# A change to a kernel

A Trainium2 kernel in raw Bass. Each change is traced through the code before it is run; then its result is given, and at the end why.

## The inputs

The reference program's inputs, by name, type and shape:

~~~text
L0_attn_x: float32 [2, 4096, 256]
L0_attn_time_mix_k: float32 [256]
L0_attn_time_mix_v: float32 [256]
L0_attn_time_mix_r: float32 [256]
L0_attn_W_k: float32 [256, 256]
L0_attn_W_v: float32 [256, 256]
L0_attn_W_r: float32 [256, 256]
L0_attn_W_o: float32 [256, 256]
L0_attn_time_decay: float32 [256]
L0_attn_time_first: float32 [256]
L0_ffn_w1_w: float32 [1024, 256]
L0_ffn_w1_s: float32 [1024]
L0_ffn_w2_w: float32 [1024, 256]
L0_ffn_w2_s: float32 [1024]
L0_ffn_h1_w: float32 [1024, 1024]
L0_ffn_h1_s: float32 [1024]
L0_ffn_h2_w: float32 [1024, 1024]
L0_ffn_h2_s: float32 [1024]
L0_ffn_w3_w: float32 [256, 1024]
L0_ffn_w3_s: float32 [256]
~~~

## The kernel

This version passes the check below. Parts that the changes do not touch are left out, as marked.

~~~python
from contextlib import ExitStack
from types import SimpleNamespace
import numpy as np
from concourse import mybir
F32 = mybir.dt.float32
F32R = mybir.dt.float32r
BF16 = mybir.dt.bfloat16
U16 = mybir.dt.uint16
I32 = mybir.dt.int32
ALU = mybir.AluOpType
ACT = mybir.ActivationFunctionType
AX_X = mybir.AxisListType.X
P = 128
LN_EPS = 1e-5
WKV_EPS = 1e-9
WARM = (40, 8, 20, 12)
CLAMP = 30.0
LOWEST = float(np.finfo(np.float32).min)
RSQRT_SEED = 0x5F3759DF
NEWTON_STEPS = 3
def stand_alone(eng, spare, tile):
    if not isinstance(tile, int):
        eng.sem_inc(spare, 1)
class Tally:
    def __init__(self, ctx, nc, name, per, unit=1, ahead=1):
        self.sem = ctx.enter_context(nc.semaphore(name))
        self.per, self.unit, self.ahead = per, unit, ahead
    def start(self, eng):
        eng.sem_inc(self.sem, self.per * self.unit)
    def wait(self, eng, tile, k=None):
        k = self.per if k is None else k
        eng.wait_ge(self.sem, tile * (self.per * self.unit) + (self.ahead * self.per + k) * self.unit)
    def add(self, instruction):
        instruction.then_inc(self.sem, self.unit)
        return instruction
class Chain:
    def __init__(self, ctx, nc, name, per=0):
        self.sem = ctx.enter_context(nc.semaphore(name))
        self.per, self.n = per, 0
    def link(self, instruction):
        instruction.then_inc(self.sem, 1)
        self.n += 1
    def wait(self, eng, tile):
        eng.wait_ge(self.sem, tile * self.per + self.n)
    def end_tile(self):
        assert self.n == self.per, (self.n, self.per)
        self.n = 0
def build(nc, x, vectors, w_mix, w_ffn, s3, out):
    n_seq, T, D = x.shape
    DC = D // P
    H = 1024
    HC = H // P
    TILE = 512
    SEG = TILE // n_seq
    HALVES = SEG // P
    NB = TILE // P
    NT = T // SEG
    SW = DC * TILE
    W12, HH, W3 = DC * H, HC * H, HC * D
# ... lines 60 to 62 left out
    with ExitStack() as ctx:
        def sb(name, shape, dt=F32):
            return ctx.enter_context(nc.sbuf_tensor(name, shape, dt))
        def overlay(name, shape, dt):
            with nc.sbuf_tensor(name, shape, dt) as t:
                return t
        def tally(name, per, unit=1, ahead=1):
            return Tally(ctx, nc, name, per, unit, ahead)
        NW = 2 * W12 + 2 * HH + W3
        w_raw = overlay("w_raw", [P, NW], F32)
        w_rnd = sb("w_rnd", [P, NW], F32R)
        wm = sb("wm", [P, 4, DC, D])
        x_in = sb("x_in", [P, NB, D])
# ... lines 76 to 78 left out
        mix_v = sb("mix_v", [P, DC, TILE])
# ... lines 80 to 85 left out
        x1_next = sb("x1_next", [P, NB, D])
        x1 = sb("x1", [P, NB, D])
        norm_first = overlay("norm_first", [P, NB * D], F32)
# ... lines 89 to 94 left out
        s3_row = sb("s3_row", [P, D])
        ident = sb("ident", [P, P])
        carry_x = sb("carry_x", [P, DC, n_seq, 1])
        carry_p = sb("carry_p", [P, DC, n_seq, 1])
        carry_q = sb("carry_q", [P, DC, n_seq, 1])
        stats = sb("stats", [P, NB, 6])
        moments = sb("moments", [P, NB, 2])
        var = sb("var", [P, NB])
        shifted = sb("shifted", [P, NB], I32)
        rstd = sb("rstd", [P, NB])
        newton = sb("newton", [P, 2, NB])
        low_sums = sb("low_sums", [P, NW // W12])
        low_max = sb("low_max", [1, 1])
        ones = sb("ones", [P, 1])
        general = sb("general", [1, 1], I32)
        F = [ctx.enter_context(nc.psum_tensor(f"ffn{i}", [P, 512], F32)) for i in range(4)]
        A = [ctx.enter_context(nc.psum_tensor(f"att{i}", [P, 512], F32)) for i in range(4)]
        PAIRS = [(F[2], F[3]), (F[0], F[1]), (A[0], A[1]), (A[2], A[3])]
        KVR_BANK = [2, 3, 0, 1, 2, 3]
        tmk, tmv, tmr, decay, first = (vec[:, DC * j:DC * (j + 1)] for j in range(5))
        s1, s2, sh1, sh2 = (vec[:, 5 * DC + HC * j:5 * DC + HC * (j + 1)] for j in range(4))
        norm_ch = norm[:].rearrange("p (c t) -> p c t", c=DC)
        out_tok = mix_v[:].rearrange("p c t -> p (c t)").rearrange("p (b d) -> p b d", b=NB)
        def by_seq(ap):
            return ap.rearrange("p c (n t) -> p c n t", n=n_seq)
        def by_block(ap):
            return ap.rearrange("p (b d) -> p b d", b=NB)
        now, before = seq[:, :, :, 1:], seq[:, :, :, 0:SEG]
        def ffn_weights(w):
            a = 0
            parts = []
            for n, c in ((W12, DC), (W12, DC), (HH, HC), (HH, HC), (W3, HC)):
                parts.append(w[:, a:a + n].rearrange("p (c o) -> p c o", c=c))
                a += n
            return parts
        ld_const = ctx.enter_context(nc.semaphore("ld_const"))
        ld_first = [ctx.enter_context(nc.semaphore(f"ld_first{n}")) for n in range(n_seq)]
        LOADS = [W12, W12, HH // 2, HH // 2, HH // 2, HH // 2, W3]
        ld_w = [ctx.enter_context(nc.semaphore(f"ld_w{k}")) for k in range(len(LOADS))]
        setup_pool = ctx.enter_context(nc.semaphore("setup_pool"))
        setup_dve = ctx.enter_context(nc.semaphore("setup_dve"))
        setup_ident = ctx.enter_context(nc.semaphore("setup_ident"))
        spare = ctx.enter_context(nc.semaphore("spare"))
        flag_sum = ctx.enter_context(nc.semaphore("flag_sum"))
        flag_set = ctx.enter_context(nc.semaphore("flag_set"))
        low_done = ctx.enter_context(nc.semaphore("low_done"))
        flag_max = ctx.enter_context(nc.semaphore("flag_max"))
        rounded_w1, rounded_w2, rounded_h1, rounded_h2_3 = (ctx.enter_context(nc.semaphore(n)) for n in (
            "rounded_w1", "rounded_w2", "rounded_h1", "rounded_h2_3"))
        def tallies(prefix, **per):
            return {name: tally(prefix + name, k, ahead=0 if prefix else 1) for name, k in per.items()}
        def mixing(prefix, n_seqs, links_dve=0, links_pool=0):
            blocks = n_seqs * HALVES
            return dict(
                pe=tallies(prefix, pe_xT=DC, pe_kvr=3 * DC, pe_wo=n_seqs, pe_x2T=DC),
                act=tallies(prefix, act_x=4, act_kvr=3 * DC, act_exp=5, act_x2=DC),
                dve=tallies(prefix, dve_seed1=1, dve_seed2=1, dve_norm1=blocks, dve_norm2=blocks, dve_mix=3 * DC, dve_pre=4,
                            dve_q=1, dve_y=1, dve_x1=n_seqs, dve_x2=DC),
                pool=tallies(prefix, pool_rs1=1, pool_rs2=1, pool_num=1, pool_x1=1),
                chains=dict(dve_chain=Chain(ctx, nc, prefix + "dve_chain", links_dve),
                            pool_chain=Chain(ctx, nc, prefix + "pool_chain", links_pool)))
        def span(m, first_seq, n_seqs, banks, tok):
            names = {k: v for group in m.values() for k, v in group.items()}
            return SimpleNamespace(
                seqs=slice(first_seq, first_seq + n_seqs), pairs=range(first_seq, first_seq + n_seqs),
                blocks=range(first_seq * HALVES, (first_seq + n_seqs) * HALVES),
                cols=slice(first_seq * SEG, (first_seq + n_seqs) * SEG), banks=banks, tok=by_block(tok[:]), **names)
        in_first, in_loop = mixing("first_", 1), mixing("", n_seq, 41, 2 * (4 * NEWTON_STEPS - 1) + 2)
        FIRST = [span(in_first, n, 1, (A, F)[n], norm_first) for n in range(n_seq)]
        WHOLE = span(in_loop, 0, n_seq, A, norm)
        def hand_over(eng, name):
            for first, whole in zip(in_first[name].values(), in_loop[name].values()):
                first.wait(eng, n_seq - 1)
                eng.sem_inc(whole.sem, 2 * whole.per)
            chain = in_loop["chains"].get(name + "_chain")
            if chain:
                eng.sem_inc(chain.sem, chain.per)
        pe_a, pe_b, pe_h1, pe_h2, pe_w3 = (tally(n, k) for n, k in (("pe_a", HC), ("pe_b", HC), ("pe_h1", HC), ("pe_h2", HC), ("pe_w3", 2)))
        act_silu, act_hi, act_hi1, act_h1, act_hi2, act_h2 = (tally(n, HC) for n in ("act_silu", "act_hi", "act_hi1", "act_h1", "act_hi2", "act_h2"))
# ... lines 174 to 180 left out
        def _(sp):
            st_out.start(sp)
            def load_x(t):
                WHOLE.dve_x1.wait(sp, t - 1)
                for n in range(n_seq):
                    ld_x.add(sp.dma_start(x_in[:, HALVES * n:HALVES * (n + 1), :], x_tiles[n, t]))
            def store(i):
                for j in range(2):
                    pool_out.wait(sp, i, j + 1)
                    st_out.add(sp.dma_start(out_tiles[j, i], out_tok[:, HALVES * j:HALVES * (j + 1), :]))
            for n in range(n_seq):
                sp.dma_start(x_in[:, HALVES * n:HALVES * (n + 1), :], x_tiles[n, 0]).then_inc(ld_first[n], 16)
            sp.dma_start(vec[:], vectors).then_inc(ld_const, 16)
            sp.dma_start(wm[:], w_mix).then_inc(ld_const, 16)
            sp.dma_start(s3_row[:], s3.broadcast_to([P, D])).then_inc(ld_const, 16)
            a = 0
            for n, loaded in zip(LOADS, ld_w):
                sp.dma_start(w_raw[:, a:a + n], w_ffn[:, a:a + n]).then_inc(loaded, 16)
                a += n
            for n in range(n_seq):
                sp.wait_ge(ld_first[n], 16)
            sp.sem_inc(ld_x.sem, 2 * 16 * n_seq)
            with sp.Fori(0, NT - 1) as i:
                load_x(i + 1)
                store(i)
            store(NT - 1)
            st_out.wait(sp, NT - 1)
        @block.tensor
        def _(pe):
            for t in (pe_a, pe_b, pe_h1, pe_h2, pe_w3):
                t.start(pe)
            def keep_warm(n):
                for _ in range(n):
                    pe.matmul(F[3][:, 0:P], ident[:], ident[:], start=True, stop=True)
            def transposed(s, bank, b, c):
                return pe.transpose(bank[:, b * P:(b + 1) * P], s.tok[:, b, c * P:(c + 1) * P], ident[:])
            def transpose_x(s, t):
                s.dve_norm1.wait(pe, t)
                for c in range(DC):
                    for b in s.blocks:
                        mm = transposed(s, s.banks[c], b, c)
                    s.pe_xT.add(mm)
            def project(s, t):
                for j in range(3 * DC):
                    which, e = divmod(j, DC)
                    src = (mix_k, mix_v, mix_r)[which]
                    s.dve_mix.wait(pe, t, (which + 1) * DC)
                    if j >= 4:
                        s.act_kvr.wait(pe, t, j - 3)
                    for c in range(DC):
                        mm = pe.matmul(s.banks[KVR_BANK[j]][:, s.cols], wm[:, which, c, e * P:(e + 1) * P], src[:, c, s.cols],
                                       start=(c == 0), stop=(c == DC - 1))
                    s.pe_kvr.add(mm)
            def project_out(s, t):
                s.dve_y.wait(pe, t)
                for b in s.blocks:
                    for c in range(DC):
                        mm = pe.matmul(s.banks[b // 2][:, (b % 2) * D:(b % 2 + 1) * D], v_sb[:, c, b * P:(b + 1) * P],
                                       wm[:, 3, c, :], start=(c == 0), stop=(c == DC - 1))
                    if b % 2:
                        s.pe_wo.add(mm)
            def transpose_x2(s, t):
                s.dve_norm2.wait(pe, t)
                for c in range(DC):
                    for b in s.blocks:
                        mm = transposed(s, s.banks[2 + c], b, c)
                    s.pe_x2T.add(mm)
            def mlp(exact):
                w1, w2, wh1, wh2, w3 = ffn_weights(w_rnd if exact else w_raw)
                def act(ap):
                    return ap if exact else ap.bitcast(F32)
                def gate(i):
# ... lines 253 to 257 left out
                    for m, j in order:
# ... lines 259 to 266 left out
                        done.add(mm)
                def hidden(i, w, hi, lo, hi_ready, ready, before_, evacuated, done, chunks):
                    for m in chunks:
                        if m < 4:
# ... lines 271 to 282 left out
                        done.add(mm)
                def hidden1(i, chunks):
                    if exact and 0 in chunks:
                        pe.wait_ge(rounded_h1, 1)
                    hidden(i, wh1, ha_hi, ha_lo, act_hi, dve_lo, lambda m: (dve_lo, 6), dve_lo1, pe_h1, chunks)
                def hidden2(i, chunks):
                    if exact and 0 in chunks:
                        pe.wait_ge(rounded_h2_3, 1)
                    hidden(i, wh2, hb_hi, hb_lo, act_hi1, dve_lo1, lambda m: (dve_lo1, m + 5), dve_lo2, pe_h2, chunks)
                def last(i):
                    if exact:
                        pe.wait_ge(rounded_h2_3, 2)
                    dve_lo2.wait(pe, i, 6)
                    for b in range(NB):
                        bank = F[b // 2][:, (b % 2) * D:(b % 2 + 1) * D]
                        for c in range(HC):
                            if b == 0 and c >= 6:
                                dve_lo2.wait(pe, i, c + 1)
                            pe.matmul(bank, act(ha_hi[:, c, b * P:(b + 1) * P]), w3[:, c, :], start=(c == 0), stop=False)
                            mm = pe.matmul(bank, act(ha_lo[:, c, b * P:(b + 1) * P]), w3[:, c, :], start=False, stop=(c == HC - 1))
                        if b % 2:
                            pe_w3.add(mm)
                with pe.Fori(0, NT - 1) as i:
# ... lines 306 to 314 left out
                    transpose_x2(WHOLE, i + 1)
                    last(i)
                i = NT - 1
                gate(i)
                hidden1(i, range(HC))
                hidden2(i, range(HC))
                last(i)
            pe.wait_ge(setup_pool, 1)
            keep_warm(WARM[0])
            for n, s in enumerate(FIRST):
                transpose_x(s, n)
            keep_warm(WARM[1])
            pe.wait_ge(ld_const, 16 * 3)
            for n, s in enumerate(FIRST):
                project(s, n)
            FIRST[-1].act_kvr.wait(pe, n_seq - 1)
            keep_warm(WARM[2])
            for n, s in enumerate(FIRST):
                project_out(s, n)
            keep_warm(WARM[3])
            pe.wait_ge(setup_dve, 1)
            pe.wait_ge(low_done, NW // W12)
            pe.matmul(F[0][0:1, 0:NW // W12], ones[:], low_sums[:], start=True, stop=True).then_inc(flag_sum, 1)
            for n, s in enumerate(FIRST):
                transpose_x2(s, n)
            hand_over(pe, "pe")
            pe.wait_ge(flag_set, 1)
            flag = pe.value_load(general[0:1, 0:1], min_val=0, max_val=1)
            with pe.If(flag > 0):
                mlp(exact=False)
            with pe.Else():
                mlp(exact=True)
        @block.scalar
        def _(act):
            for t in (act_silu, act_hi, act_hi1, act_h1, act_hi2, act_h2):
                t.start(act)
            def copy_x(s, t):
                if s is WHOLE:
                    s.pool_num.wait(act, t - 1)
                    s.act_x.wait(act, t - 1)
                s.act_x.add(act.activation(seq[:, :, s.seqs, 0:1], carry_x[:, :, s.seqs], ACT.Copy))
                for c in range(DC):
                    s.pe_xT.wait(act, t, c + 1)
                    s.act_x.add(act.activation(now[:, c, s.seqs], s.banks[c][:].rearrange("p (n t) -> p n t", n=n_seq)[:, s.seqs], ACT.Copy))
                s.act_x.wait(act, t, 3)
                s.act_x.add(act.activation(carry_x[:, :, s.seqs], seq[:, :, s.seqs, SEG:SEG + 1], ACT.Copy))
            def copy_kvr(s, t):
                for j in range(3 * DC):
                    which, e = divmod(j, DC)
                    s.pe_kvr.wait(act, t, j + 1)
                    s.act_kvr.add(act.activation((k_sb, v_sb, r_sb)[which][:, e, s.cols], s.banks[KVR_BANK[j]][:, s.cols], ACT.Copy))
            def exps(s, t):
                s.dve_pre.wait(act, t)
                for ap, sign in ((mix_r, -1.0), (norm_ch, 1.0), (mix_v, 1.0), (mix_k, -1.0)):
                    s.act_exp.add(act.activation(ap[:, :, s.cols], ap[:, :, s.cols], ACT.Exp, scale=sign))
                s.act_kvr.wait(act, t)
                s.act_exp.add(act.activation(r_sb[:, :, s.cols], r_sb[:, :, s.cols], ACT.Exp, scale=-1.0))
            def round_x2(s, t):
                for c in range(DC):
                    s.pe_x2T.wait(act, t, c + 1)
                    s.act_x2.add(act.activation(x2_hi[:, c, s.cols], s.banks[2 + c][:, s.cols], ACT.Copy))
            def gate(i):
                def silu(m):
                    pe_a.wait(act, i, m + 1)
                    if m >= 2:
                        dve_prod.wait(act, i, m - 1)
                    act_silu.add(act.activation(mix_k[:, m % 2, :], PAIRS[m % 4][0][:], ACT.Silu, scale=s1[:, m:m + 1]))
                def hi(m):
                    dve_prod.wait(act, i, m + 1)
                    act_hi.add(act.activation(ha_hi[:, m, :], PAIRS[m % 4][1][:], ACT.Copy))
# ... lines 385 to 388 left out
                hi(HC - 1)
            def gelu(i, m, scale, ready, hi, hi_done, done):
                ready.wait(act, i, m + 1)
                hi_done.add(act.activation(hi[:, m, :], F[m % 4][:], ACT.Gelu, scale=scale[:, m:m + 1]))
                hi_done.wait(act, i, m + 1)
                done.add(act.activation(F[m % 4][:], F[m % 4][:], ACT.Gelu, scale=scale[:, m:m + 1]))
            def gelu1(i, m):
                gelu(i, m, sh1, pe_h1, hb_hi, act_hi1, act_h1)
            def gelu2(i, m):
                gelu(i, m, sh2, pe_h2, ha_hi, act_hi2, act_h2)
            act.wait_ge(setup_pool, 2)
            halves = w_raw[:].bitcast(U16).rearrange("p (n two) -> p n two", two=2)[:, :, 0]
            ends = np.cumsum(LOADS)
            def check_piece(k):
                load = int(np.searchsorted(ends, W12 * k, side="right"))
                act.wait_ge(ld_w[load], 16)
                act.wait_ge(low_done, k)
                act.activation(unused[:], halves[:, W12 * k:W12 * (k + 1)], ACT.Copy,
                               accum_out=low_sums[:, k:k + 1]).then_inc(low_done, 1)
            for n, s in enumerate(FIRST):
                copy_x(s, n)
            check_piece(0)
            check_piece(1)
            for n, s in enumerate(FIRST):
                copy_kvr(s, n)
            for n, s in enumerate(FIRST):
                exps(s, n)
            for k in range(2, NW // W12):
                check_piece(k)
            act.wait_ge(flag_set, 1)
            flag = act.value_load(general[0:1, 0:1], min_val=0, max_val=1)
            with act.If(flag == 0):
                act.activation(w_rnd[:, W12:2 * W12], w_raw[:, W12:2 * W12], ACT.Copy).then_inc(rounded_w2, 1)
            for n, s in enumerate(FIRST):
                round_x2(s, n)
            hand_over(act, "act")
            with act.If(flag == 0):
                a = 2 * W12
                act.activation(w_rnd[:, a:a + HH], w_raw[:, a:a + HH], ACT.Copy).then_inc(rounded_h1, 1)
            with act.Fori(0, NT - 1) as i:
# ... lines 429 to 449 left out
        def _(dve):
            for t in (dve_prod, dve_lo, dve_lo1, dve_lo2, dve_fin):
                t.start(dve)
            def link(s, instruction):
                s.dve_chain.link(instruction)
            def settle(s, t):
                s.dve_chain.wait(dve, t)
            def statistics(s, t, src, seed):
                b0, b1 = s.blocks[0], s.blocks[-1] + 1
                settle(s, t)
                for b in s.blocks:
                    link(s, dve.bn_stats(stats[:, b, :], src[:, b, :]))
                settle(s, t)
                stand_alone(dve, spare, t)
                for b in s.blocks:
                    link(s, dve.bn_aggr(moments[:, b, :], stats[:, b, :]))
                settle(s, t)
                link(s, dve.tensor_scalar(var[:, b0:b1], moments[:, b0:b1, 1], LN_EPS, None, ALU.add))
                settle(s, t)
                link(s, dve.tensor_scalar(shifted[:, b0:b1], var[:, b0:b1].bitcast(I32), 1, None, ALU.arith_shift_right))
                settle(s, t)
                seed.add(dve.tensor_scalar(rstd[:, b0:b1].bitcast(I32), shifted[:, b0:b1], -1.0, float(RSQRT_SEED), ALU.mult, ALU.add))
            def normalise(s, t, src, refined, done):
                refined.wait(dve, t)
                for b in s.blocks:
                    done.add(dve.tensor_scalar(s.tok[:, b, :], src[:, b, :], moments[:, b, 0:1], rstd[:, b:b + 1],
                                               ALU.subtract, ALU.mult))
            def ln1_statistics(s, t):
                statistics(s, t, x_in, s.dve_seed1)
            def ln1(s, t):
                normalise(s, t, x_in, s.pool_rs1, s.dve_norm1)
            def mix(s, t):
                s.act_x.wait(dve, t)
                if s is WHOLE:
                    st_out.wait(dve, t - 2)
                    dve_prod.wait(dve, t - 1)
                link(s, dve.tensor_tensor(by_seq(norm_ch)[:, :, s.seqs], now[:, :, s.seqs], before[:, :, s.seqs], ALU.subtract))
                settle(s, t)
                for dst, tm in ((mix_k, tmk), (mix_v, tmv), (mix_r, tmr)):
                    for c in range(DC):
                        s.dve_mix.add(dve.scalar_tensor_tensor(
                            by_seq(dst[:])[:, c, s.seqs], by_seq(norm_ch)[:, c, s.seqs], tm[:, c:c + 1], before[:, c, s.seqs],
                            ALU.mult, ALU.add))
            def running_max(s, t):
                s.act_kvr.wait(dve, t, DC)
                s.dve_mix.wait(dve, t)
                link(s, dve.tensor_copy(seq[:, :, s.seqs, 0:1], carry_p[:, :, s.seqs]))
                settle(s, t)
                for c in range(DC):
                    for n in s.pairs:
                        link(s, dve.tensor_tensor_scan(
                            now[:, c, n, :], decay[:, c:c + 1].broadcast_to([P, SEG]), by_seq(k_sb[:])[:, c, n, :],
                            carry_p[:, c, n, :], ALU.add, ALU.max))
                settle(s, t)
                link(s, dve.tensor_copy(carry_p[:, :, s.seqs], seq[:, :, s.seqs, SEG:SEG + 1]))
            def exponents(s, t):
                k4, p4 = by_seq(k_sb[:])[:, :, s.seqs], before[:, :, s.seqs]
                s.pe_kvr.wait(dve, t, DC)
                for c in range(DC):
                    link(s, dve.scalar_tensor_tensor(by_seq(mix_k[:])[:, c, s.seqs], k4[:, c], first[:, c:c + 1], p4[:, c], ALU.add, ALU.subtract))
                for c in range(DC):
                    link(s, dve.scalar_tensor_tensor(by_seq(norm_ch)[:, c, s.seqs], p4[:, c], decay[:, c:c + 1], k4[:, c], ALU.add, ALU.subtract))
                settle(s, t)
                s.pe_kvr.wait(dve, t, 2 * DC)
                e, g = mix_k[:, :, s.cols], norm_ch[:, :, s.cols]
                s.dve_pre.add(dve.tensor_scalar(mix_v[:, :, s.cols], e, 0.0, -CLAMP, ALU.min, ALU.max))
                s.dve_pre.wait(dve, t, 1)
                s.dve_pre.add(dve.tensor_scalar(e, e, 0.0, CLAMP, ALU.max, ALU.min))
                s.pe_kvr.wait(dve, t, 3 * DC)
                s.dve_pre.add(dve.tensor_scalar(mix_r[:, :, s.cols], g, 0.0, CLAMP, ALU.max, ALU.min))
                s.dve_pre.wait(dve, t, 3)
                s.dve_pre.add(dve.tensor_scalar(g, g, 0.0, -CLAMP, ALU.min, ALU.max))
            def recurrence(s, t):
                s.act_exp.wait(dve, t, 2)
                new = mix_r[:, :, s.cols]
                link(s, dve.tensor_tensor(new, new, v_sb[:, :, s.cols], ALU.mult))
                settle(s, t)
                link(s, dve.tensor_copy(seq[:, :, s.seqs, 0:1], carry_q[:, :, s.seqs]))
                for c in range(DC):
                    for n in s.pairs:
                        link(s, dve.tensor_tensor_scan(
                            now[:, c, n, :], by_seq(norm_ch)[:, c, n, :], by_seq(mix_r[:])[:, c, n, :],
                            carry_q[:, c, n, :], ALU.mult, ALU.add))
                settle(s, t)
                s.dve_q.add(dve.tensor_copy(carry_q[:, :, s.seqs], seq[:, :, s.seqs, SEG:SEG + 1]))
            def denominator(s, t):
                s.act_exp.wait(dve, t)
                k_, r_ = k_sb[:, :, s.cols], r_sb[:, :, s.cols]
                link(s, dve.scalar_tensor_tensor(k_, mix_k[:, :, s.cols], WKV_EPS, mix_v[:, :, s.cols], ALU.add, ALU.add))
                settle(s, t)
                link(s, dve.scalar_tensor_tensor(r_, r_, 1.0, k_, ALU.add, ALU.mult))
                settle(s, t)
            def invert(s, t):
                for c in range(DC):
                    link(s, dve.reciprocal(k_sb[:, c, s.cols], r_sb[:, c, s.cols]))
            def weigh(s, t):
                s.pool_num.wait(dve, t)
                settle(s, t)
                s.dve_y.add(dve.tensor_tensor(v_sb[:, :, s.cols], mix_r[:, :, s.cols], k_sb[:, :, s.cols], ALU.mult))
            def residual(s, t):
                if s is WHOLE:
                    s.pool_x1.wait(dve, t - 1)
                for k, j in enumerate(s.pairs):
                    s.pe_wo.wait(dve, t, k + 1)
                    s.dve_x1.add(dve.tensor_tensor(x1_next[:, 2 * j:2 * j + 2, :], s.banks[j][:].rearrange("p (b d) -> p b d", b=2),
                                                   x_in[:, 2 * j:2 * j + 2, :], ALU.add))
            def ln2_statistics(s, t):
                s.dve_x1.wait(dve, t)
                statistics(s, t, x1_next, s.dve_seed2)
            def ln2(s, t):
                normalise(s, t, x1_next, s.pool_rs2, s.dve_norm2)
            def rest_x2(s, t):
                for c in range(DC):
                    s.act_x2.wait(dve, t, c + 1)
                    s.dve_x2.add(dve.tensor_tensor(x2_lo[:, c, s.cols], s.banks[2 + c][:, s.cols], x2_hi[:, c, s.cols].bitcast(F32),
                                                   ALU.subtract))
            def prod(i, m):
                act_silu.wait(dve, i, m + 1)
                pe_b.wait(dve, i, m + 1)
                b = PAIRS[m % 4][1]
                dve_prod.add(dve.scalar_tensor_tensor(b[:], b[:], s2[:, m:m + 1], mix_k[:, m % 2, :], ALU.mult, ALU.mult))
            def lo(i, m):
                act_hi.wait(dve, i, m + 1)
                dve_lo.add(dve.tensor_tensor(ha_lo[:, m, :], PAIRS[m % 4][1][:], ha_hi[:, m, :].bitcast(F32), ALU.subtract))
            def lo1(i, m):
                act_h1.wait(dve, i, m + 1)
                dve_lo1.add(dve.tensor_tensor(hb_lo[:, m, :], F[m % 4][:], hb_hi[:, m, :].bitcast(F32), ALU.subtract))
            def lo2(i, m):
                act_h2.wait(dve, i, m + 1)
                dve_lo2.add(dve.tensor_tensor(ha_lo[:, m, :], F[m % 4][:], ha_hi[:, m, :].bitcast(F32), ALU.subtract))
            def finish(i):
                st_out.wait(dve, i - 1)
                for j in range(2):
                    pe_w3.wait(dve, i, j + 1)
                    dve_fin.add(dve.tensor_tensor(out_tok[:, 2 * j:2 * j + 2, :], F[j][:].rearrange("p (b d) -> p b d", b=2),
                                                  s3_row[:].rearrange("p (a d) -> p a d", a=1).broadcast_to([P, 2, D]), ALU.mult))
            dve.memset(ones[:], 1.0).then_inc(setup_dve, 1)
            first_parts = list(enumerate(FIRST))
            for n, s in first_parts:
                dve.wait_ge(ld_first[n], 16)
                ln1_statistics(s, n)
            for n, s in first_parts:
                ln1(s, n)
            dve.wait_ge(ld_const, 16 * 3)
            dve.wait_ge(setup_pool, 2)
            for n, s in first_parts:
                mix(s, n)
            for n, s in first_parts:
                running_max(s, n)
                exponents(s, n)
            for n, s in first_parts:
                recurrence(s, n)
            (_, s0), (_, s1_) = first_parts
            denominator(s0, 0)
            invert(s0, 0)
            denominator(s1_, 1)
            weigh(s0, 0)
            invert(s1_, 1)
            weigh(s1_, 1)
            for n, s in first_parts:
                residual(s, n)
                ln2_statistics(s, n)
            dve.wait_ge(flag_sum, 1)
            dve.tensor_reduce(low_max[:], F[0][0:1, 0:NW // W12], AX_X, ALU.max).then_inc(flag_max, 1)
            dve.wait_ge(flag_max, 1)
            dve.tensor_scalar(general[:], low_max[:], 1.0, None, ALU.min).then_inc(flag_set, 1)
            for n, s in first_parts:
                ln2(s, n)
            dve.wait_ge(flag_set, 1)
            flag = dve.value_load(general[0:1, 0:1], min_val=0, max_val=1)
            with dve.If(flag == 0):
                dve.tensor_copy(w_rnd[:, 0:W12], w_raw[:, 0:W12]).then_inc(rounded_w1, 1)
            for n, s in first_parts:
                rest_x2(s, n)
            hand_over(dve, "dve")
            with dve.If(flag == 0):
                a = 2 * W12 + HH
                dve.tensor_copy(w_rnd[:, a:a + HH], w_raw[:, a:a + HH]).then_inc(rounded_h2_3, 1)
                dve.tensor_copy(w_rnd[:, a + HH:], w_raw[:, a + HH:]).then_inc(rounded_h2_3, 1)
            def gate(i):
                prod(i, 0)
                for m in range(1, HC - 2):
                    prod(i, m)
                    lo(i, m - 1)
                lo(i, HC - 3)
                for m in range(HC - 2, HC):
                    prod(i, m)
                for m in range(HC - 2, HC):
                    lo(i, m)
            with dve.Fori(0, NT - 1) as i:
                t = i + 1
                gate(i)
                ld_x.wait(dve, t)
                ln1_statistics(WHOLE, t)
                lo1(i, 0)
                ln1(WHOLE, t)
                lo1(i, 1)
                lo1(i, 2)
                mix(WHOLE, t)
                lo1(i, 3)
                lo1(i, 4)
                running_max(WHOLE, t)
                exponents(WHOLE, t)
                recurrence(WHOLE, t)
                lo1(i, 5)
                denominator(WHOLE, t)
                for m in range(6, HC):
                    lo1(i, m)
                invert(WHOLE, t)
                weigh(WHOLE, t)
                for m in range(5):
                    lo2(i, m)
                residual(WHOLE, t)
                ln2_statistics(WHOLE, t)
                lo2(i, 5)
                ln2(WHOLE, t)
                for m in range(6, HC):
                    lo2(i, m)
                rest_x2(WHOLE, t)
                finish(i)
                WHOLE.dve_chain.end_tile()
            i = NT - 1
            gate(i)
# ... lines 673 to 678 left out
        def _(pool):
            pool_out.start(pool)
            def settle(s, t):
                s.pool_chain.wait(pool, t)
            def refine(s, t, seed, done):
                b = slice(s.blocks[0], s.blocks[-1] + 1)
                y, u, w = rstd[:, b], newton[:, 0, b], newton[:, 1, b]
                link = s.pool_chain.link
                seed.wait(pool, t)
                for step in range(NEWTON_STEPS):
                    link(pool.tensor_tensor(u, y, y, ALU.mult))
                    settle(s, t)
                    link(pool.tensor_tensor(w, u, var[:, b], ALU.mult))
                    settle(s, t)
                    stand_alone(pool, spare, t)
                    link(pool.tensor_scalar(u, w, -0.5, 1.5, ALU.mult, ALU.add))
                    settle(s, t)
                    last = pool.tensor_tensor(y, y, u, ALU.mult)
                    if step < NEWTON_STEPS - 1:
                        link(last)
                        settle(s, t)
                    else:
                        done.add(last)
            def numerator(s, t):
                s.act_exp.wait(pool, t, 4)
                s.dve_q.wait(pool, t)
                v_, old_q = v_sb[:, :, s.cols], by_seq(norm_ch)[:, :, s.seqs]
                s.pool_chain.link(pool.tensor_tensor(v_, mix_v[:, :, s.cols], v_, ALU.mult))
                s.pool_chain.link(pool.tensor_tensor(old_q, by_seq(mix_k[:])[:, :, s.seqs], before[:, :, s.seqs], ALU.mult))
                settle(s, t)
                s.pool_num.add(pool.tensor_tensor(mix_r[:, :, s.cols], v_, norm_ch[:, :, s.cols], ALU.add))
            def add_x1(i):
                WHOLE.pool_x1.wait(pool, i)
                for j in range(2):
                    dve_fin.wait(pool, i, j + 1)
                    o = out_tok[:, 2 * j:2 * j + 2, :]
                    pool_out.add(pool.tensor_tensor(o, o, x1[:, 2 * j:2 * j + 2, :], ALU.add))
            def keep_x1(s, t):
                s.dve_x1.wait(pool, t)
                if s is WHOLE:
                    pool_out.wait(pool, t - 1)
                    stand_alone(pool, spare, t)
                b = slice(s.blocks[0], s.blocks[-1] + 1)
                s.pool_x1.add(pool.tensor_copy(x1[:, b, :], x1_next[:, b, :]))
            pool.memset(ident[:], 0.0).then_inc(setup_ident, 1)
            pool.wait_ge(setup_ident, 1)
            pool.affine_select(out=ident[:], in_=ident[:], compare_op=ALU.not_equal, fill=1.0, base=0,
                               pattern=[[-1, P]], channel_multiplier=1).then_inc(setup_pool, 1)
            pool.memset(carry_x[:], 0.0)
            pool.memset(carry_q[:], 0.0)
            pool.memset(carry_p[:], LOWEST).then_inc(setup_pool, 1)
            for n, s in enumerate(FIRST):
                refine(s, n, s.dve_seed1, s.pool_rs1)
            for n, s in enumerate(FIRST):
                numerator(s, n)
            for n, s in enumerate(FIRST):
                refine(s, n, s.dve_seed2, s.pool_rs2)
            for n, s in enumerate(FIRST):
                keep_x1(s, n)
            hand_over(pool, "pool")
            with pool.Fori(0, NT - 1) as i:
                refine(WHOLE, i + 1, WHOLE.dve_seed1, WHOLE.pool_rs1)
                numerator(WHOLE, i + 1)
                refine(WHOLE, i + 1, WHOLE.dve_seed2, WHOLE.pool_rs2)
                add_x1(i)
                keep_x1(WHOLE, i + 1)
                WHOLE.pool_chain.end_tile()
            add_x1(NT - 1)
_ORDER = ("x", "vectors", "w_mix", "w_ffn", "s3")
def kernel(**inputs):
# ... lines 749 to 751 left out
    def columns(v):
        return v.reshape(-1, P).T
    def by_input(w):
        return w.T.reshape(-1, P, w.shape[0]).transpose(1, 0, 2)
# ... lines 756 to 766 left out
    args = [nc.dram_tensor(f"in_{k}", arrays[f"in_{k}"].shape, F32, kind="ExternalInput").ap() for k in _ORDER]
    args.append(nc.dram_tensor("out", a["attn_x"].shape, F32, kind="ExternalOutput").ap())
# ... lines 769 to 772 left out
~~~

## The check

Each version is built for the chip and then run in the instruction-level simulator with its race detector on. The run must end, and the outputs must be finite and agree with the reference within bounds. A version can fail by a data race, a semaphore race, a deadlock, NaN or inf, wrong values, a read of memory that it has not written, or a refusal by the build. The simulator fills memory that was never written with NaN and refuses most reads of bytes that still belong to an earlier tile.

## Change 1, to the kernel above

~~~diff
--- before.py
+++ after.py
@@ -13,7 +13,7 @@
 P = 128
 LN_EPS = 1e-5
 WKV_EPS = 1e-9
-WARM = (40, 8, 20, 12)
+WARM = (21, 1, 8, 2)
 CLAMP = 30.0
 LOWEST = float(np.finfo(np.float32).min)
 RSQRT_SEED = 0x5F3759DF
@@ -102,7 +102,7 @@
         var = sb("var", [P, NB])
         shifted = sb("shifted", [P, NB], I32)
         rstd = sb("rstd", [P, NB])
-        newton = sb("newton", [P, 2, NB])
+        newton = sb("newton", [P, NB])
         low_sums = sb("low_sums", [P, NW // W12])
         low_max = sb("low_max", [1, 1])
         ones = sb("ones", [P, 1])
@@ -148,9 +148,9 @@
             return dict(
                 pe=tallies(prefix, pe_xT=DC, pe_kvr=3 * DC, pe_wo=n_seqs, pe_x2T=DC),
                 act=tallies(prefix, act_x=4, act_kvr=3 * DC, act_exp=5, act_x2=DC),
-                dve=tallies(prefix, dve_seed1=1, dve_seed2=1, dve_norm1=blocks, dve_norm2=blocks, dve_mix=3 * DC, dve_pre=4,
+                dve=tallies(prefix, dve_norm1=blocks, dve_norm2=blocks, dve_mix=3 * DC, dve_pre=4,
                             dve_q=1, dve_y=1, dve_x1=n_seqs, dve_x2=DC),
-                pool=tallies(prefix, pool_rs1=1, pool_rs2=1, pool_num=1, pool_x1=1),
+                pool=tallies(prefix, pool_num=1, pool_x1=1),
                 chains=dict(dve_chain=Chain(ctx, nc, prefix + "dve_chain", links_dve),
                             pool_chain=Chain(ctx, nc, prefix + "pool_chain", links_pool)))
         def span(m, first_seq, n_seqs, banks, tok):
@@ -159,11 +159,11 @@
                 seqs=slice(first_seq, first_seq + n_seqs), pairs=range(first_seq, first_seq + n_seqs),
                 blocks=range(first_seq * HALVES, (first_seq + n_seqs) * HALVES),
                 cols=slice(first_seq * SEG, (first_seq + n_seqs) * SEG), banks=banks, tok=by_block(tok[:]), **names)
-        in_first, in_loop = mixing("first_", 1), mixing("", n_seq, 41, 2 * (4 * NEWTON_STEPS - 1) + 2)
+        in_first, in_loop = mixing("first_", 1), mixing("", n_seq, 61, 2)
         FIRST = [span(in_first, n, 1, (A, F)[n], norm_first) for n in range(n_seq)]
         WHOLE = span(in_loop, 0, n_seq, A, norm)
         def hand_over(eng, name):
-            for first, whole in zip(in_first[name].values(), in_loop[name].values()):
+            for first, whole in reversed(list(zip(in_first[name].values(), in_loop[name].values()))):
                 first.wait(eng, n_seq - 1)
                 eng.sem_inc(whole.sem, 2 * whole.per)
             chain = in_loop["chains"].get(name + "_chain")
@@ -209,9 +209,10 @@
         def _(pe):
             for t in (pe_a, pe_b, pe_h1, pe_h2, pe_w3):
                 t.start(pe)
-            def keep_warm(n):
+            def keep_warm(n, moving):
+                bank = F[3][:, 0:moving.free_size()]
                 for _ in range(n):
-                    pe.matmul(F[3][:, 0:P], ident[:], ident[:], start=True, stop=True)
+                    pe.matmul(bank, ident[:], moving, start=True, stop=True)
             def transposed(s, bank, b, c):
                 return pe.transpose(bank[:, b * P:(b + 1) * P], s.tok[:, b, c * P:(c + 1) * P], ident[:])
             def transpose_x(s, t):
@@ -220,8 +221,8 @@
                     for b in s.blocks:
                         mm = transposed(s, s.banks[c], b, c)
                     s.pe_xT.add(mm)
-            def project(s, t):
-                for j in range(3 * DC):
+            def project(s, t, chunks=range(3 * DC)):
+                for j in chunks:
                     which, e = divmod(j, DC)
                     src = (mix_k, mix_v, mix_r)[which]
                     s.dve_mix.wait(pe, t, (which + 1) * DC)
@@ -320,18 +321,22 @@
                 hidden2(i, range(HC))
                 last(i)
             pe.wait_ge(setup_pool, 1)
-            keep_warm(WARM[0])
+            keep_warm(WARM[0], ident[:])
             for n, s in enumerate(FIRST):
                 transpose_x(s, n)
-            keep_warm(WARM[1])
             pe.wait_ge(ld_const, 16 * 3)
-            for n, s in enumerate(FIRST):
-                project(s, n)
+            w_k = wm[:, 0, :, :].rearrange("p c d -> p (c d)")
+            FIRST[-1].act_x.wait(pe, n_seq - 1)
+            keep_warm(WARM[1], w_k)
+            for n, s in enumerate(FIRST):
+                project(s, n, range(DC))
+            for n, s in enumerate(FIRST):
+                project(s, n, range(DC, 3 * DC))
             FIRST[-1].act_kvr.wait(pe, n_seq - 1)
-            keep_warm(WARM[2])
+            keep_warm(WARM[2], w_k)
             for n, s in enumerate(FIRST):
                 project_out(s, n)
-            keep_warm(WARM[3])
+            keep_warm(WARM[3], w_k)
             pe.wait_ge(setup_dve, 1)
             pe.wait_ge(low_done, NW // W12)
             pe.matmul(F[0][0:1, 0:NW // W12], ones[:], low_sums[:], start=True, stop=True).then_inc(flag_sum, 1)
@@ -358,8 +363,8 @@
                     s.act_x.add(act.activation(now[:, c, s.seqs], s.banks[c][:].rearrange("p (n t) -> p n t", n=n_seq)[:, s.seqs], ACT.Copy))
                 s.act_x.wait(act, t, 3)
                 s.act_x.add(act.activation(carry_x[:, :, s.seqs], seq[:, :, s.seqs, SEG:SEG + 1], ACT.Copy))
-            def copy_kvr(s, t):
-                for j in range(3 * DC):
+            def copy_kvr(s, t, chunks=range(3 * DC)):
+                for j in chunks:
                     which, e = divmod(j, DC)
                     s.pe_kvr.wait(act, t, j + 1)
                     s.act_kvr.add(act.activation((k_sb, v_sb, r_sb)[which][:, e, s.cols], s.banks[KVR_BANK[j]][:, s.cols], ACT.Copy))
@@ -408,12 +413,14 @@
             for n, s in enumerate(FIRST):
                 copy_x(s, n)
             check_piece(0)
-            check_piece(1)
-            for n, s in enumerate(FIRST):
-                copy_kvr(s, n)
+            for n, s in enumerate(FIRST):
+                copy_kvr(s, n, range(DC))
+                check_piece(1 + n)
+            for n, s in enumerate(FIRST):
+                copy_kvr(s, n, range(DC, 3 * DC))
             for n, s in enumerate(FIRST):
                 exps(s, n)
-            for k in range(2, NW // W12):
+            for k in range(3, NW // W12):
                 check_piece(k)
             act.wait_ge(flag_set, 1)
             flag = act.value_load(general[0:1, 0:1], min_val=0, max_val=1)
@@ -454,8 +461,7 @@
                 s.dve_chain.link(instruction)
             def settle(s, t):
                 s.dve_chain.wait(dve, t)
-            def statistics(s, t, src, seed):
-                b0, b1 = s.blocks[0], s.blocks[-1] + 1
+            def statistics(s, t, src):
                 settle(s, t)
                 for b in s.blocks:
                     link(s, dve.bn_stats(stats[:, b, :], src[:, b, :]))
@@ -463,21 +469,31 @@
                 stand_alone(dve, spare, t)
                 for b in s.blocks:
                     link(s, dve.bn_aggr(moments[:, b, :], stats[:, b, :]))
-                settle(s, t)
-                link(s, dve.tensor_scalar(var[:, b0:b1], moments[:, b0:b1, 1], LN_EPS, None, ALU.add))
-                settle(s, t)
-                link(s, dve.tensor_scalar(shifted[:, b0:b1], var[:, b0:b1].bitcast(I32), 1, None, ALU.arith_shift_right))
-                settle(s, t)
-                seed.add(dve.tensor_scalar(rstd[:, b0:b1].bitcast(I32), shifted[:, b0:b1], -1.0, float(RSQRT_SEED), ALU.mult, ALU.add))
-            def normalise(s, t, src, refined, done):
-                refined.wait(dve, t)
+            def reciprocal_deviation(s, t, blocks):
+                b = slice(blocks[0], blocks[-1] + 1)
+                v, y, u = var[:, b], rstd[:, b], newton[:, b]
+                settle(s, t)
+                link(s, dve.tensor_scalar(v, moments[:, b, 1], LN_EPS, None, ALU.add))
+                settle(s, t)
+                link(s, dve.tensor_scalar(shifted[:, b], v.bitcast(I32), 1, None, ALU.arith_shift_right))
+                settle(s, t)
+                link(s, dve.tensor_scalar(y.bitcast(I32), shifted[:, b], -1.0, float(RSQRT_SEED), ALU.mult, ALU.add))
+                settle(s, t)
+                for _ in range(NEWTON_STEPS):
+                    link(s, dve.tensor_tensor(u, y, y, ALU.mult))
+                    settle(s, t)
+                    link(s, dve.scalar_tensor_tensor(u, u, -0.5, v, ALU.mult, ALU.mult))
+                    settle(s, t)
+                    link(s, dve.scalar_tensor_tensor(y, u, 1.5, y, ALU.add, ALU.mult))
+                    settle(s, t)
+            def normalise(s, t, src, done):
                 for b in s.blocks:
                     done.add(dve.tensor_scalar(s.tok[:, b, :], src[:, b, :], moments[:, b, 0:1], rstd[:, b:b + 1],
                                                ALU.subtract, ALU.mult))
             def ln1_statistics(s, t):
-                statistics(s, t, x_in, s.dve_seed1)
+                statistics(s, t, x_in)
             def ln1(s, t):
-                normalise(s, t, x_in, s.pool_rs1, s.dve_norm1)
+                normalise(s, t, x_in, s.dve_norm1)
             def mix(s, t):
                 s.act_x.wait(dve, t)
                 if s is WHOLE:
@@ -555,9 +571,9 @@
                                                    x_in[:, 2 * j:2 * j + 2, :], ALU.add))
             def ln2_statistics(s, t):
                 s.dve_x1.wait(dve, t)
-                statistics(s, t, x1_next, s.dve_seed2)
+                statistics(s, t, x1_next)
             def ln2(s, t):
-                normalise(s, t, x1_next, s.pool_rs2, s.dve_norm2)
+                normalise(s, t, x1_next, s.dve_norm2)
             def rest_x2(s, t):
                 for c in range(DC):
                     s.act_x2.wait(dve, t, c + 1)
@@ -588,6 +604,7 @@
             for n, s in first_parts:
                 dve.wait_ge(ld_first[n], 16)
                 ln1_statistics(s, n)
+            reciprocal_deviation(s, n, range(NB))
             for n, s in first_parts:
                 ln1(s, n)
             dve.wait_ge(ld_const, 16 * 3)
@@ -609,12 +626,13 @@
             for n, s in first_parts:
                 residual(s, n)
                 ln2_statistics(s, n)
+            reciprocal_deviation(s, n, range(NB))
+            for n, s in first_parts:
+                ln2(s, n)
             dve.wait_ge(flag_sum, 1)
             dve.tensor_reduce(low_max[:], F[0][0:1, 0:NW // W12], AX_X, ALU.max).then_inc(flag_max, 1)
             dve.wait_ge(flag_max, 1)
             dve.tensor_scalar(general[:], low_max[:], 1.0, None, ALU.min).then_inc(flag_set, 1)
-            for n, s in first_parts:
-                ln2(s, n)
             dve.wait_ge(flag_set, 1)
             flag = dve.value_load(general[0:1, 0:1], min_val=0, max_val=1)
             with dve.If(flag == 0):
@@ -642,6 +660,7 @@
                 ld_x.wait(dve, t)
                 ln1_statistics(WHOLE, t)
                 lo1(i, 0)
+                reciprocal_deviation(WHOLE, t, WHOLE.blocks)
                 ln1(WHOLE, t)
                 lo1(i, 1)
                 lo1(i, 2)
@@ -662,6 +681,7 @@
                 residual(WHOLE, t)
                 ln2_statistics(WHOLE, t)
                 lo2(i, 5)
+                reciprocal_deviation(WHOLE, t, WHOLE.blocks)
                 ln2(WHOLE, t)
                 for m in range(6, HC):
                     lo2(i, m)
@@ -680,25 +700,6 @@
             pool_out.start(pool)
             def settle(s, t):
                 s.pool_chain.wait(pool, t)
-            def refine(s, t, seed, done):
-                b = slice(s.blocks[0], s.blocks[-1] + 1)
-                y, u, w = rstd[:, b], newton[:, 0, b], newton[:, 1, b]
-                link = s.pool_chain.link
-                seed.wait(pool, t)
-                for step in range(NEWTON_STEPS):
-                    link(pool.tensor_tensor(u, y, y, ALU.mult))
-                    settle(s, t)
-                    link(pool.tensor_tensor(w, u, var[:, b], ALU.mult))
-                    settle(s, t)
-                    stand_alone(pool, spare, t)
-                    link(pool.tensor_scalar(u, w, -0.5, 1.5, ALU.mult, ALU.add))
-                    settle(s, t)
-                    last = pool.tensor_tensor(y, y, u, ALU.mult)
-                    if step < NEWTON_STEPS - 1:
-                        link(last)
-                        settle(s, t)
-                    else:
-                        done.add(last)
             def numerator(s, t):
                 s.act_exp.wait(pool, t, 4)
                 s.dve_q.wait(pool, t)
@@ -728,18 +729,12 @@
             pool.memset(carry_q[:], 0.0)
             pool.memset(carry_p[:], LOWEST).then_inc(setup_pool, 1)
             for n, s in enumerate(FIRST):
-                refine(s, n, s.dve_seed1, s.pool_rs1)
-            for n, s in enumerate(FIRST):
                 numerator(s, n)
-            for n, s in enumerate(FIRST):
-                refine(s, n, s.dve_seed2, s.pool_rs2)
             for n, s in enumerate(FIRST):
                 keep_x1(s, n)
             hand_over(pool, "pool")
             with pool.Fori(0, NT - 1) as i:
-                refine(WHOLE, i + 1, WHOLE.dve_seed1, WHOLE.pool_rs1)
                 numerator(WHOLE, i + 1)
-                refine(WHOLE, i + 1, WHOLE.dve_seed2, WHOLE.pool_rs2)
                 add_x1(i)
                 keep_x1(WHOLE, i + 1)
                 WHOLE.pool_chain.end_tile()
~~~

### Trace

1. The diff in order.
   - `WARM` gets smaller counts.
   - `newton` becomes `[P, NB]`.
   - The tallies `dve_seed1/2` and `pool_rs1/2` go.
   - Loop chain lengths become 61 (DVE) and 2 (Pool).
   - `hand_over` walks its tallies in reverse.
   - `keep_warm` takes a moving operand and writes up to 512 columns of `F[3]`.
   - `project` and `copy_kvr` take `chunks`. PE and ACT now run j=0..1 for both spans, then j=2..5 for both. This touches `pe_kvr`, `act_kvr`, banks A and F, and `mix_k/v/r`.
   - PE waits for `act_x` before the second warm-up.
   - `check_piece` calls are interleaved.
   - The Newton steps move from Pool to DVE (`reciprocal_deviation`); `refine` goes.
   - `ln2` moves ahead of the flag work.

2. Sizes. `transpose_x2` uses `s.banks[2 + c]` for c<DC, and `project_out` packs two D-wide blocks in a 512-column bank, so D=256 and DC=2. HALVES=2 and n_seq=2, so SEG=256, and the cols are 0:256 and 256:512. `w_k` has DC*D=512 fp32 columns, one full bank, and both operands are fp32. `ident` is covered by `setup_pool`, and `wm` by `ld_const` at 48.

3. Does the wide warm-up destroy anything in `F[3]`? At WARM[1] nothing useful is there, since span 1's x transposes use F[0] and F[1]. At WARM[2], `FIRST[-1].act_kvr.wait(pe, n_seq - 1)` means 12, so every projection has been copied. At WARM[3], `project_out` has used A[0] and F[1]. The later x2 transposes into F[3] follow on PE, whose matmuls complete in program order. Closed.

4. Newton on DVE. Per call: three set-up links and 3×3 step links, 12. Each `statistics` has 4+4=8 in the loop. Two norms give 40 against the old 2×(8+2)=20, so 41−20+40=61 matches. Pool keeps the two links of `numerator`. Each dependent pair has `settle` between, the last one before `normalise`. The algebra is u=y², u=−0.5·u·v, y=(u+1.5)·y, which is right. In the prologue both spans share one chain, and `range(NB)` covers all four blocks after both `bn_aggr` groups. Every word of `var`, `shifted`, `rstd` and `newton` is written before it is read.

5. Removed Pool waits: did `refined.wait` also protect `norm`? In the loop, `ln1` overwrites `norm`; the old Pool reader `numerator` is covered by `weigh`'s `s.pool_num.wait`, and the old PE reader by `rest_x2`'s wait on `act_x2`. For `ln2`, `weigh` again covers Pool. Closed.

6. `hand_over` reversed: each pair still gets its own wait and its own increment of `2 * whole.per`; all the waits are on work already issued. `ln2` before the flag needs nothing from the flag. `check_piece` runs 0, then 1 and 2, then 3..10 of 11 pieces. No cycle appears.

7. Now the split of `project`. Both spans of FIRST come from one `in_first`, so they share `pe_kvr` (per=6, ahead=0). The threshold is t*6+k. New PE order and values after each `s.pe_kvr.add(mm)`:
   - s0 j0, j1: 1, 2
   - s1 j0, j1: 3, 4
   - s0 j2, j3, j4, j5: 5, 6, 7, 8
   - s1 j2..j5: 9..12

   The old order gave s0 1..6 and s1 7..12, which the thresholds encode.

8. Do ACT's waits still hold? `copy_kvr(s0, range(2))` waits 1, 2: right. s1 waits 7, 8, real values 3, 4: late but safe. Does it deadlock? PE reaches 8 after s0 j5, and j4, j5 need `act_kvr` 1, 2, which s0's copies supply. ACT then has `act_kvr`=4. s0 j2..j5 wait 3..6, but ACT has already passed 8, so those results are complete; `act_kvr` goes to 8. PE s1 j4, j5 wait 7, 8: met. ACT s1 j2..j5 wait 9..12: right. No deadlock, and ACT reads no bank early.

9. Does `exps(s0)`'s `act_kvr` wait at 6 cover `r_sb`, written at counts 7, 8? PE s1 j5 waited for `act_kvr` 8 before its count 12, and ACT waited for 12 before its own s1 j5 copy. The order arrives indirectly. Closed.

10. DVE's waits. `running_max(s0)` waits `act_kvr` 2: s0's k copies, right. For s1 it waits 8, after the real 4: safe. `recurrence(s0)` reads `v_sb` written at 5, 6, already covered by that 8.

11. `exponents(s0)`, t=0, first waits `s.pe_kvr.wait(dve, t, DC)`, value 2, then writes `mix_k[:, :, 0:256]`. PE's readers are s0 j0 and j1, counts 1 and 2. Good.

12. Next comes `s.pe_kvr.wait(dve, t, 2 * DC)`, value 4, then `dve.tensor_scalar(mix_v[:, :, s.cols], e, 0.0, -CLAMP, ALU.min, ALU.max)`, a write of `mix_v` columns 0:256. Are PE's readers of those bytes finished? They are s0 j2 and j3, `src = (mix_k, mix_v, mix_r)[which]` with which=1, at counts 5 and 6. Count 4 is s1's j1, which reads `mix_k` columns 256:512. So the wait lets the write start before s0's v projections.

13. Does another edge cover it? DVE's earlier waits are `ld_first`, `ld_const`, `setup_pool`, `pe_kvr`≥2, `act_kvr`≥2, `dve_mix`, its own chain, and `act_x`. ACT's copies of s0 j0, j1 depend on `pe_kvr` 2 only. None follows PE count 5 or 6. The wait for `act_kvr` 8 belongs to `running_max(s1)`, which DVE reaches after `exponents(s0)`. The overwrite is unordered against the read.

14. The same for `mix_r`: `s.pe_kvr.wait(dve, t, 3 * DC)` is 6, then `mix_r[:, :, 0:256]` is written, while its readers s0 j4, j5 are counts 7, 8. A second unordered pair. For s1, values 8, 10, 12 fit the real counts.

15. Is it a semaphore race instead? Only PE increments `pe_kvr` here, in its own order, so a value always denotes the same matmul; the matmul is just the wrong one. Would values be wrong? The scan work of `running_max(s0)` delays DVE, so PE may well have read first; wrong values are possible, not certain.

16. Forecast: the missing order on `mix_v` between PE's s0 j2/j3 reads and DVE's clamp write is met first, the `mix_r` pair next. Both exist in the ordering whatever the timing, and the race detector should report a data race. The remaining doubt is whether it reports pairs that did not overlap in time.

Verdict before the run: it fails with a data race (chance of passing: 5 in 100).

### Result

The version failed with a data race.

~~~text
RaceCondition: Single-core race (core 0)
WRITE(mix_v) without proper synchronization with prior op READ(mix_v) which is PE instruction #41, but this WRITE is only synchronized with PE instructions through #38.
Prior Instruction I-169 :  PE Matmult wait:S[first_dve_mix]>=4 out=[dt.float32@att1_set:[[512, 128], [1, 256]]] in=[dt.float32@mix_v_set:[[1024, 128], [1, 256]], dt.float32@wm_set+640:[[2048, 128], [1, 128]]] start_tensor_calc=True stop_tensor_calc=False tile_size=(128, 128) tile_position=(0, 0) 
Current Instruction I-2646 : DVE TensorScalarPtr wait:S[first_pe_kvr]>=4 out=[dt.float32@mix_v_set:[[1024, 128], [512, 2], [1, 256]]] in=[dt.float32@mix_k_set:[[1024, 128], [512, 2], [1, 256]], 0, -30] op0=AluOpType.min reverse0=False op1=AluOpType.max reverse1=False apply_transpose=False is_tensor_scalar_addr=False is_scalar_tensor_tensor=False is_tensor_tensor_scan=False negate_second_output=False  update:S[first_dve_pre]++1
~~~

## Trying a fix

Step 12 found it: the WRITE is I-2646, DVE's first clamp into `mix_v` at `first_pe_kvr` >= 4; the READ is I-169, PE #41, in a v projection, while that wait covers only through #38. Step 14's `mix_r` pair needs 8; both waits get DC more for `FIRST[0]`.

~~~diff
--- before.py
+++ after.py
@@ -527,10 +527,11 @@
                     link(s, dve.scalar_tensor_tensor(by_seq(norm_ch)[:, c, s.seqs], p4[:, c], decay[:, c:c + 1], k4[:, c], ALU.add, ALU.subtract))
                 settle(s, t)
-                s.pe_kvr.wait(dve, t, 2 * DC)
+                later = DC if s is FIRST[0] else 0
+                s.pe_kvr.wait(dve, t, 2 * DC + later)
                 e, g = mix_k[:, :, s.cols], norm_ch[:, :, s.cols]
                 s.dve_pre.add(dve.tensor_scalar(mix_v[:, :, s.cols], e, 0.0, -CLAMP, ALU.min, ALU.max))
                 s.dve_pre.wait(dve, t, 1)
                 s.dve_pre.add(dve.tensor_scalar(e, e, 0.0, CLAMP, ALU.max, ALU.min))
-                s.pe_kvr.wait(dve, t, 3 * DC)
+                s.pe_kvr.wait(dve, t, 3 * DC + later)
                 s.dve_pre.add(dve.tensor_scalar(mix_r[:, :, s.cols], g, 0.0, CLAMP, ALU.max, ALU.min))
                 s.dve_pre.wait(dve, t, 3)
~~~

Span 0 now waits for 6 and 8, the counts of its v and r projections; span 1 keeps 10 and 12. PE reaches 8 with `act_kvr` 2 and the finished mixes, needing nothing from DVE's clamps, so no cycle arises. The r copies stay ordered as step 9 says. The main risk is a hidden second fault in the moved Newton work, `ln2` or left-out overlays. Chance of passing: 88 in 100.

The patched version passed the check.

The pass bears out the waits of 6 and 8; no second fault showed in the Newton work or `ln2`. It does not isolate the `mix_r` wait, and the patched version was not run on a chip. The patch cures the fault and adds no more order than those reads need. Left as they were are the late thresholds 7 and 8 in `copy_kvr` for the second span's k copies, really counts 3 and 4. Separate `pe_kvr` tallies per span would make both the clamp thresholds and these two exact.

## Why change 1 failed

The rule that decides the case is that a wait orders only the work its count covers; it follows from the code and the message. Before the change each span ran all six j in a row, so 4 and 6 on the shared tally meant the first span's own v and r projections, and the clamps came after those reads.

A chip is exposed too: the Trainium skill's architecture page calls unsynchronised concurrent access a real hazard, though whether the clamp would win the race is not run.

The trace in hindsight. The forecast of a data race was right. Steps 7, 12 and 13 decided it, and they hold: the new count order, value 4 standing for the second span's j=1, and no other edge reaching counts 5 and 6. Recounted, the 61 DVE links, the 11 pieces and the second span's 10 and 12 hold as well. Its 8 is safe, but later than the counts 3 and 4 of the `mix_k` reads that it guards.

The detector did report the pair. Step 16's doubt, whether it reports pairs that did not overlap in time, stays open, since the message gives no times. The `mix_r` pair of step 14 is not named by the message; the patched version orders it by the wait for 8. Whether values would go wrong (step 15) stays open. No deciding step rested on left-out lines.

To carry over. When the issue order of two spans sharing one counting semaphore is interleaved, recount which instruction each threshold on every waiting engine now stands for, including waits whose lines did not change.
